# A change to a kernel

A Trainium2 kernel in raw Bass. Each change is traced through the code before it is run; then its result is given, and at the end why.

## The kernel

This version passes the check below. Parts that the changes do not touch are left out, as marked.

~~~python
from contextlib import ExitStack
import numpy as np
import concourse.bass as bass
from concourse import mybir
ALU = mybir.AluOpType
ACT = mybir.ActivationFunctionType
F32 = mybir.dt.float32
BF16 = mybir.dt.bfloat16
I32 = mybir.dt.int32
AX_X = mybir.AxisListType.X
P = 128
HALF = 4
W4 = HALF * P
HP = P // 2
QP = P // 4
# ... lines 16 to 22 stand in the diff
MB = 4
LAGB = 3
# ... lines 25 to 27 left out
def nth(i, part=1, of=1):
    return of * i + part
def build(nc, x, wqkv, wba, wo, ln1, ln2, w1, b1, w2, b2, gate_t, ecb, wd, sh_gu, sh_down,
          c_ident, c_incl, c_after, c_level, c_eye, c_restart, c_slot, out):
    B, T, D = x.shape
    H = wo.shape[1]
    F = w1.shape[1]
    FB = F // P
    E = gate_t.shape[1]
    I = HP
    EG = E // NG
    HALVES = H // HALF
    STEPS = T // P
    TILES = B * STEPS
    GROUPS = TILES * HALVES
    CHUNKS = TILES // CHUNK
# ... lines 44 to 64 left out
    with ExitStack() as ctx:
        def sb(name, shape, dt=F32):
            return ctx.enter_context(nc.sbuf_tensor(name, shape, dt))
        def ps(name):
            return ctx.enter_context(nc.psum_tensor(name, [P, W4], F32))
        def dram(name, shape, dt=F32):
            return nc.dram_tensor(name, shape, dt, kind="Internal").ap()
# ... lines 72 to 84 left out
        ident = sb("ident", [P, P])
        incl = sb("incl", [P, P])
        after = sb("after", [P, P])
        level = sb("level", [P, P])
# ... lines 89 to 96 stand in the diff
        xn = sb("xn", [P, TILES, P])
        stat = sb("stat", [P, TILES, 6])
# ... lines 99 to 102 left out
        beta = sb("beta", [P, TILES, H])
        la = sb("la", [P, TILES, H])
        dec = sb("dec", [P, 3, TILES, H])
# ... lines 106 to 111 stand in the diff
        place = [0]
        def here(n):
            at = place[0]
            place[0] += n
            assert place[0] <= REGION, place[0]
            return region[:, at:at + n]
        n0 = here(2 * CHUNK * P).rearrange("p (a j d) -> p a j d", a=2, j=CHUNK)
        xnT = here(CHUNK * P).rearrange("p (j d) -> p j d", j=CHUNK)
        nTc = here(CHUNK * P).rearrange("p (j d) -> p j d", j=CHUNK)
        place[0] = KEEP
# ... lines 122 to 127 stand in the diff
        sfc = here(NT * E).rearrange("p (t e) -> p t e", t=NT)
        gmx = here(NT * NG).rearrange("p (t e) -> p t e", t=NT)
# ... lines 130 to 157 left out
        row = sb("row", [P, TILES, TOPK], I32)
# ... lines 159 to 183 left out
        qk = sb("qk", [P, 2, 2, W4])
        ssq = sb("ssq", [P, 2 * HALF])
        rn = sb("rn", [P, 3, 2 * HALF])
# ... lines 187 to 201 stand in the diff
        blkP = sb("blkP", [NQ, BASE, BASE])
        base = sb("base", [P, 2, HALVES, HALF, P])
        blocks_dram = dram("blocks_scratch", (NK, H, BASE, BASE))
        inverted_dram = dram("inverted_scratch", (NK, 2 * H, BASE * BASE))
        Wt = sb("Wt", [P, 2, W4])
        Tm = sb("Tm", [P, W4])
        Qm = sb("Qm", [P, W4])
        S = sb("S", [P, B, H, P])
        R = sb("R", [P, W4])
        U = sb("U", [P, W4])
        OT = sb("OT", [P, 2, W4])
# ... lines 213 to 224 left out
        psA = [ps("psA0"), ps("psA1")]
        psB = [ps("psB0"), ps("psB1")]
# ... lines 227 to 229 left out
        psLM = [psM, psL]
        Z0 = CHUNK * E
        def sem(name):
            return ctx.enter_context(nc.semaphore(name))
# ... lines 234 to 236 left out
        constants_ready = sem("constants_ready")
        passed = sem("passed")
        x_in = [sem(f"x_in{k}") for k in range(CHUNKS)]
# ... lines 240 to 285 left out
        hats_ready = sem("hats_ready")
        kdec_ready = sem("kdec_ready")
# ... lines 288 to 307 stand in the diff
        W_done = sem("W_done")
        T_ready = sem("T_ready")
        W_ready = sem("W_ready")
# ... lines 311 to 365 left out
        def heads(t, n=HALF):
            return t.rearrange("p (h d) -> p h d", h=n)
        def along(t, n):
            return t.unsqueeze(len(t.shape)).to_broadcast([*t.shape, n])
        def across(t, n):
            return t.unsqueeze(1).to_broadcast([t.shape[0], n, t.shape[1]])
        def tile(s):
            return s // 2
# ... lines 374 to 382 left out
        def alive(s, total=GROUPS):
            return 0 <= s < total
# ... lines 385 to 393 left out
        def _(sp):
# ... lines 395 to 401 left out
                sp.dma_start(nT[:, t % 4, :], nT_dram[t]).then_inc(nT_in[t % 4], 16)
# ... lines 403 to 415 stand in the diff
                    sp.dma_start(blocks_dram[k].rearrange("h j i -> j h i"),
                                 MA[c, r:r + 2, :, 0, c].rearrange("j g h i -> j (g h) i")).then_inc(blocks_out, 16)
# ... lines 418 to 420 left out
            def inverses_in_place(t):
                sp.wait_ge(block_steps, nth(t, 2 * BASE, 2 * BASE))
                for a in range(2):
                    sp.dma_start(inverted_dram[:, a * H:(a + 1) * H, :],
# ... lines 425 to 431 stand in the diff
                                 inverted_dram[k].rearrange("n (j i) -> j n i", j=BASE)).then_inc(base_ready, 16)
# ... lines 433 to 490 left out
            for c in range(1, CHUNKS):
# ... lines 492 to 494 left out
            sp.dma_start(b2_sb[:], b2.partition_broadcast(P)).then_inc(weights, 16)
            sp.dma_start(ecb_sb[:], ecb.partition_broadcast(P)).then_inc(weights, 16)
            spill_nT(0)
# ... lines 498 to 504 stand in the diff
                t = tile(s - 2)
# ... lines 506 to 510 left out
                for f in finals_at(s - 2):
# ... lines 512 to 517 stand in the diff
                    if q is not None:
                        load_experts(q)
# ... lines 520 to 523 left out
                if s + 1 < CHUNKS:
                    spill_nT(s + 1)
                if s == min(3, CHUNKS):
                    sp.wait_ge(n0_turned, CHUNKS)
                    sp.wait_ge(logits_done, CHUNKS)
                    sp.wait_ge(nT_out, 16 * CHUNKS)
# ... lines 530 to 535 left out
                    load_rows(nb)
                if qa is not None:
# ... lines 538 to 543 stand in the diff
                    store_s(ft)
                for f in finals_at(s + 1):
# ... lines 546 to 553 left out
        def _(pe):
            def chunk_T(c):
# ... lines 556 to 559 left out
                for j in range(CHUNK):
                    last = nc.tensor.transpose(psB[j // HALF][:, (j % HALF) * P:(j % HALF + 1) * P], xn[:, c * CHUNK + j, :], ident[:])
                last.then_inc(xn_turned, 1)
                for j in range(CHUNK):
                    last = nc.tensor.transpose(psC[j // HALF][:, (j % HALF) * P:(j % HALF + 1) * P], n0[:, c % 2, j, :], ident[:])
                last.then_inc(n0_turned, 1)
# ... lines 566 to 572 stand in the diff
                last.then_inc(logits_done, 1)
                pe.wait_ge(nTc_ready, nth(c, 2, 2))
                for j in range(CHUNK):
                    last = nc.tensor.matmul(bank[:, Z0 + j * NZ:Z0 + (j + 1) * NZ], nTc[:, j, :], wba_sb[:], start=True, stop=True)
                last.then_inc(z_done, 1)
            def cum(c):
                pe.wait_ge(logalpha_ready, nth(c))
                bank = psLM[c % 2]
                n = CHUNK * H
                rhs = la[:, c * CHUNK:(c + 1) * CHUNK, :].rearrange("p t h -> p (t h)")
                nc.tensor.matmul(bank[:, Z0:Z0 + n], ones[:], rhs, start=True, stop=True)
                nc.tensor.matmul(bank[:, Z0 + 2 * n:Z0 + 3 * n], incl[:], rhs, start=True, stop=True)
# ... lines 585 to 591 stand in the diff
                nc.tensor.matmul(psM[:, 0:E], onesb[:], chosen[:, 17 + TILES - 1, :], start=False, stop=True).then_inc(counts_done, 1)
            def ranks(hh):
# ... lines 594 to 599 left out
                nc.tensor.matmul(psM[:, 0:NT * E], earlier[:], chosen[:, 17 + hh * NT:17 + (hh + 1) * NT, :].rearrange("p t e -> p (t e)"),
                                 start=False, stop=True).then_inc(ranks_done, 1)
            def begin():
                pe.wait_ge(early_weights, n_early)
                pe.wait_ge(constants_ready, 2)
# ... lines 605 to 608 left out
            def project(s, what, bank):
                half = s % 2
                return nc.tensor.matmul(psA[bank][:], nT[:, tile(s) % 4, :],
                                        wqkv_sb[:, what, half * W4:(half + 1) * W4], start=True, stop=True)
            def project_qk(s):
                pe.wait_ge(nT_in[tile(s) % 4], nth(tile(s) // 4, 16, 16))
                if alive(s - 1):
                    pe.wait_ge(MA_ready, nth(s - 1, 1, 2))
                project(s, 0, 0).then_inc(q_done, 1)
                if alive(s - 1):
                    pe.wait_ge(MA_ready, nth(s - 1, 2, 2))
# ... lines 620 to 623 left out
            def turn_hat(which, bank):
                for h in range(HALF):
                    last = nc.tensor.transpose(psA[bank][:, h * P:(h + 1) * P], hat[:, which, h * P:(h + 1) * P], ident[:])
                return last
            def turn_kq(s):
                pe.wait_ge(hats_ready, nth(s, 1, 2))
                pe.wait_ge(k_ready, nth(s))
                turn_hat(0, 1).then_inc(k_turned, 1)
# ... lines 632 to 649 stand in the diff
                    nc.tensor.matmul(psA[part][:, j * 2 * P:j * 2 * P + P], kT[:, r, c], kT[:, r, c], start=True, stop=True)
                    last = nc.tensor.matmul(psA[part][:, j * 2 * P + P:(j + 1) * 2 * P], kT[:, r, c], qT[:, c], start=True, stop=True)
                last.then_inc(products_done, 1)
            def first_P(s):
                pe.wait_ge(base_ready, nth(tile(s), 16 * NK, 16 * NK))
                if alive(s - 1):
                    pe.wait_ge(W_ready, nth(s - 1, NW, NW))
                for h in range(HALF):
                    last = nc.tensor.matmul(psB[0][:, h * P:(h + 1) * P], MA[:, s % 4, h, 0, :], base[:, 0, s % 2, h, :], start=True, stop=True)
                last.then_inc(P_done, 1)
            def first_T(s):
# ... lines 661 to 664 left out
                last.then_inc(T_done, 1)
            def second_P(s):
                pe.wait_ge(T_ready, nth(s, 1, 2))
# ... lines 668 to 673 left out
            def second_T(s):
                pe.wait_ge(Q_ready, nth(s, 2, NL))
                pe.wait_ge(W_ready, nth(s, 1, NW))
# ... lines 677 to 681 left out
                last.then_inc(T_done, 1)
            def last_P(s):
                pe.wait_ge(T_ready, nth(s, 2, 2))
                pe.sem_inc(passed, 1)
# ... lines 686 to 689 left out
            def last_W(s):
                pe.wait_ge(Q_ready, nth(s, NL, NL))
                pe.wait_ge(W_ready, nth(s, NW - 1, NW))
                pe.sem_inc(passed, 1)
# ... lines 694 to 708 left out
            def rec_U(s):
                pe.wait_ge(R_ready, nth(s))
                pe.wait_ge(W_ready, nth(s, NW, NW))
# ... lines 712 to 792 left out
            def fin_T(t):
                pe.wait_ge(h0_ready, nth(t))
                nc.tensor.transpose(psL[:, 384:512], h0[:], ident[:]).then_inc(h0_turned, 1)
# ... lines 796 to 808 left out
            for s in range(NSLOTS):
# ... lines 810 to 878 left out
                if qb is not None:
# ... lines 880 to 887 stand in the diff
                    last_W(bs)
# ... lines 889 to 897 left out
        def _(act):
            def use_exp_and_ln():
                act.preload_act_table_set("natural_log_exp_and_others")
# ... lines 901 to 909 left out
            def chunk_nT(c):
# ... lines 911 to 914 left out
                for k in range(2):
                    nc.scalar.activation(nTc[:, k * HALF:(k + 1) * HALF, :], heads(psC[k][:]), ACT.Identity,
                                         bias=ln1_sb[:, 1:2], scale=ln1_sb[:, 0:1]).then_inc(nTc_ready, 1)
            def begin():
# ... lines 919 to 924 left out
                if CHUNKS > 1:
                    chunk_n0(1)
            def zero_rows(part, of):
                act.wait_ge(zeros_ready, 1)
                for i in range(part * ZEROS // of, (part + 1) * ZEROS // of):
                    act.dma_start(xs_dram[i * ZR:(i + 1) * ZR, :].rearrange("(p n) d -> p (n d)", p=P), zeros).then_inc(zeroed, 16)
            def gate_exps(c):
# ... lines 932 to 934 left out
                nc.scalar.activation(ez, zm, ACT.Exp, scale=-1.0).then_inc(expz_ready, 1)
                act.wait_ge(clamped, nth(c))
                sc = scores[:, c * CHUNK:(c + 1) * CHUNK, :]
# ... lines 938 to 943 stand in the diff
                bank = psLM[c % 2]
                n = CHUNK * H
                ts = slice(c * CHUNK, (c + 1) * CHUNK)
                nc.scalar.activation(dec[:, 0:2, ts, :], bank[:, Z0 + 2 * n:Z0 + 4 * n].rearrange("p (j t h) -> p j t h", j=2, t=CHUNK),
                                     ACT.Exp, scale=-1.0).then_inc(decays_ready, 1)
                nc.scalar.activation(dec[:, 2, ts, :], bank[:, Z0:Z0 + n].rearrange("p (t h) -> p t h", t=CHUNK), ACT.Exp, scale=-1.0).then_inc(decays_ready, 1)
# ... lines 950 to 955 stand in the diff
                if alive(s - 2):
                    act.wait_ge(hats_ready, nth(s - 2, 2, 2))
                nc.scalar.activation(qk[:, p, 0, :], psA[0][:], ACT.Silu).then_inc(q_ready, 1)
# ... lines 959 to 961 left out
                nc.scalar.activation(qk[:, p, 1, :], psA[1][:], ACT.Silu).then_inc(k_ready, 1)
# ... lines 963 to 968 left out
            def silu_v(s):
# ... lines 970 to 972 left out
                nc.scalar.activation(v[:, s % 4, :], psA[0][:], ACT.Silu).then_inc(v_ready, 1)
            def copy_kT(s):
                act.wait_ge(k_turned, nth(s))
# ... lines 976 to 988 stand in the diff
                               psB[0][0:HP, HALF * HP:W4].rearrange("p (h d) -> p h d", h=HALF)).then_inc(W_ready, 1)
# ... lines 990 to 994 left out
            def rec_OT(s):
# ... lines 996 to 998 left out
                nc.scalar.copy(OT[:, s % 2, :], psC[0][:]).then_inc(OT_ready, 1)
            def moe_xT(q):
                act.wait_ge(xs_turned, nth(q))
                nc.scalar.copy(xsT.rearrange("p j d -> p (j d)"), psM[:]).then_inc(xsT_ready, 1)
            def moe_silu(q):
                act.wait_ge(gu_done, nth(q))
                nc.scalar.activation(sgl, heads(psM[:])[:, :, 0:I], ACT.Silu).then_inc(sgl_ready, 1)
            def moe_y(q):
# ... lines 1007 to 1009 left out
                nc.scalar.copy(ey[:, q % 2].rearrange("p j d -> p (j d)"), psM[:]).then_inc(ey_ready, 1)
            def shared_xT(p):
                act.wait_ge(shx_turned, nth(p))
                nc.scalar.copy(shx[:].rearrange("p j d -> p (j d)"), psM[:, 0:2 * P]).then_inc(shx_ready, 1)
# ... lines 1014 to 1016 left out
            def shared_y(p):
# ... lines 1018 to 1020 left out
                nc.scalar.copy(shy[:].rearrange("p j d -> p (j d)"), psM[:, 0:2 * P]).then_inc(shy_ready, 1)
            def fin_gelu(t):
# ... lines 1023 to 1025 left out
                for k in range(FB):
                    nc.scalar.activation(gel[:, k, :], psL[:, k * P:(k + 1) * P], ACT.Gelu,
                                         bias=b1_sb[:, k:k + 1]).then_inc(gelu_ready, 1)
# ... lines 1029 to 1034 left out
            for s in range(NSLOTS):
# ... lines 1036 to 1056 left out
                if s + 1 < CHUNKS:
# ... lines 1058 to 1067 left out
                    moe_xT(qb)
                if c:
# ... lines 1070 to 1077 stand in the diff
                    decay_exps(s - 1)
                if s + 2 < CHUNKS:
                    chunk_n0(s + 2)
                if s < 2:
                    zero_rows(s, 2)
# ... lines 1083 to 1091 left out
        def _(dve):
            def begin():
                nc.vector.memset(ones[:], 1.0)
# ... lines 1095 to 1103 stand in the diff
                chunk_xn(0)
                nc.vector.memset(zeros, 0.0).then_inc(zeros_ready, 1)
                if CHUNKS > 1:
                    chunk_xn(1)
                chunk_xnT(0)
                chunk_clamp(0)
# ... lines 1110 to 1115 stand in the diff
                dve.wait_ge(x_in[c], 32)
                for j in range(CHUNK):
# ... lines 1118 to 1123 left out
            def chunk_xn(c):
                dve.wait_ge(rstd_ready, nth(c, 2, 6))
                for j in range(CHUNK):
                    t = c * CHUNK + j
                    nc.vector.tensor_scalar(xn[:, t, :], xn[:, t, :], mv[:, t, 0:1], r1[:, t:t + 1],
                                            ALU.subtract, ALU.mult).then_inc(xn_ready, 1)
            def chunk_xnT(c):
# ... lines 1131 to 1133 left out
                for k in range(2):
                    nc.vector.tensor_copy(xnT[:, k * HALF:(k + 1) * HALF, :], heads(psB[k][:])).then_inc(xnT_ready, 1)
            def chunk_clamp(c):
                bank = psLM[c % 2]
# ... lines 1138 to 1142 left out
                nc.vector.tensor_scalar(nz, zp[:, :, H:NZ], -1.0, 0.0, ALU.mult, ALU.max).then_inc(z_ready, 1)
                nc.vector.tensor_scalar(zm[:, :, 0:H], zp[:, :, 0:H], -80.0, None, ALU.max).then_inc(z_ready, 1)
                dve.wait_ge(z_ready, nth(c, 2, 3))
                nc.vector.scalar_tensor_tensor(zm[:, :, H:NZ], nz, 2.0, zp[:, :, H:NZ], ALU.mult, ALU.add).then_inc(z_ready, 1)
                nc.vector.tensor_scalar(scores[:, c * CHUNK:(c + 1) * CHUNK, :].rearrange("p t e -> p (t e)"), bank[:, 0:Z0],
                                        -80.0, None, ALU.max).then_inc(clamped, 1)
            def gates(c):
                dve.wait_ge(expz_ready, nth(c))
                nc.vector.tensor_scalar(ez, ez, 1.0, None, ALU.add).then_inc(sigmoid_ready, 1)
                dve.wait_ge(sigmoid_ready, nth(c, 1, 2))
                nc.vector.reciprocal(beta[:, c * CHUNK:(c + 1) * CHUNK, :], ez[:, :, 0:H]).then_inc(sigmoid_ready, 1)
            def gates_end(c):
# ... lines 1155 to 1160 stand in the diff
                    ins.then_inc(routed, 1)
                    done[0] += 1
                    dve.wait_ge(routed, done[0])
                def choose(val, thr, k, n, m, mask, dst):
# ... lines 1165 to 1170 left out
                    step(nc.vector.tensor_reduce(cnt, g, AX_X, ALU.add))
                    step(nc.vector.tensor_tensor_scan(run[:, 0:NT * n], mask, eq[:, 0:NT * n], 0.0, ALU.mult, ALU.add))
                    step(nc.vector.tensor_tensor(u, u, cnt.unsqueeze(2).to_broadcast([P, NT, n]), ALU.add))
                    step(nc.vector.scalar_tensor_tensor(u, u, k + 0.5, q, ALU.is_lt, ALU.mult))
                    step(nc.vector.tensor_tensor(dst, u, g, ALU.add))
                def groups_scored(hh):
# ... lines 1177 to 1179 left out
                    dve.wait_ge(exps_ready, (hh + 1) * CHUNKS // RH)
# ... lines 1181 to 1205 left out
                def running():
# ... lines 1207 to 1215 left out
                    dve.sem_inc(seen_ready, 1)
                def laid_out():
                    dve.wait_ge(counts_done, 1)
                    step(nc.vector.tensor_scalar(ni[:, 0:E], psM[:, 0:E], float(P - 1), None, ALU.add))
                    dve.sem_inc(counts_taken, 1)
# ... lines 1221 to 1228 left out
                def placed(hh):
# ... lines 1230 to 1233 left out
                    dve.sem_inc(ranks_taken, 1)
# ... lines 1235 to 1238 left out
                    if hh == RH - 1:
                        nc.vector.tensor_scalar(row[:], posk[:, :, 0:TOPK], 1.0, None, ALU.subtract).then_inc(rows_ready, 1)
                return groups_scored, groups_chosen, experts_chosen, running, laid_out, placed
            gt_groups = sb("gt_groups", [P, NT, NG])
            def shares(k):
                nc.vector.tensor_tensor(pick, posm, along(posk[:, :, k], E), ALU.is_equal).then_inc(shares_ready, 1)
                dve.wait_ge(shares_ready, nth(k, 1, 3))
                nc.vector.tensor_tensor(weighed, pick, scores, ALU.mult).then_inc(shares_ready, 1)
                dve.wait_ge(shares_ready, nth(k, 2, 3))
                nc.vector.tensor_reduce(share[:, k, :], weighed, AX_X, ALU.add).then_inc(shares_ready, 1)
            weighed = comb
            def block_rows(t, which):
                def step(ins, done):
                    ins.then_inc(block_steps, 1)
                    dve.wait_ge(block_steps, nth(t, done, 2 * BASE))
# ... lines 1254 to 1268 left out
            def sums(s):
# ... lines 1270 to 1272 left out
                nc.vector.tensor_reduce(ssq[:], qk2.rearrange("p a (h d) -> p (a h) d", h=HALF), AX_X, ALU.add).then_inc(sums_ready, 1)
            def hats(s):
                dve.wait_ge(norms_ready, nth(s, 2, 3))
                p = s % 2
                nc.vector.tensor_tensor(heads(hat[:, 0, :]), heads(qk[:, p, 1, :]), along(rn[:, 0, HALF:2 * HALF], P),
                                        ALU.mult).then_inc(hats_ready, 1)
                nc.vector.tensor_tensor(heads(hat[:, 1, :]), heads(qk[:, p, 0, :]), along(rn[:, 0, 0:HALF], P),
                                        ALU.mult).then_inc(hats_ready, 1)
            def copy_Tq(s):
# ... lines 1282 to 1285 left out
                nc.vector.tensor_copy(qT[:], psA[0][:]).then_inc(qT_ready, 1)
            def products(s):
                r = s % 4
                dve.wait_ge(decay_ready, nth(s))
                if alive(s - 4):
# ... lines 1291 to 1297 stand in the diff
                        d.unsqueeze(2).to_broadcast([P, 2, 2, P]), ALU.mult).then_inc(MA_ready, 1)
            def first_Q(s):
                dve.wait_ge(P_done, nth(s, 1, NL))
                if alive(s - 1):
                    dve.wait_ge(W_done, nth(s - 1))
# ... lines 1303 to 1312 stand in the diff
            def second_TW(s):
                dve.wait_ge(T_done, nth(s, 2, 2))
                nc.vector.tensor_copy(heads(Tm[QP:HP, :])[:, :, 0:QP], psB[1][QP:HP, 0:P].rearrange("p (h d) -> p h d", h=HALF)).then_inc(T_ready, 1)
                for at in (0, HP):
                    lo, hi = slice(at, at + QP), slice(at + QP, at + HP)
                    nc.vector.transpose(heads(Wt[lo, s % 2, :])[:, :, hi], psB[1][hi, 0:P].rearrange("p (h d) -> p h d", h=HALF)).then_inc(W_ready, 1)
            def last_Q(s):
                dve.wait_ge(P_done, nth(s, NL, NL))
                nc.vector.tensor_scalar(Qm[HP:P, 0:W4 // 2], psB[0][HP:P, 0:W4 // 2], -1.0, None,
                                        ALU.mult).then_inc(Q_ready, 1)
# ... lines 1323 to 1342 left out
            def moe_h(q):
                dve.wait_ge(sgl_ready, nth(q))
                nc.vector.tensor_tensor(eh, heads(psM[:])[:, :, I:2 * I], sgl, ALU.mult).then_inc(eh_ready, 1)
# ... lines 1346 to 1348 left out
            def shared_h(p):
                dve.wait_ge(shs_ready, nth(p))
                nc.vector.tensor_tensor(shh[:], psM[:].rearrange("p (j d) -> p j d", j=2)[:, :, P:2 * P], shh[:], ALU.mult).then_inc(shh_ready, 1)
# ... lines 1352 to 1354 left out
            def fin_norm(t):
# ... lines 1356 to 1358 left out
                nc.vector.tensor_tensor(x1[:], psL[:, 256:384], xn[:, t, :], ALU.add).then_inc(x1_ready, 1)
# ... lines 1360 to 1362 left out
                dve.sem_inc(passed, 1)
                nc.vector.bn_aggr(fmv[:], fstat[:]).then_inc(x1stats_ready, 1)
            def fin_h0(t):
                dve.wait_ge(x1rstd_ready, nth(t, 2, 2))
                nc.vector.tensor_scalar(h0[:], x1[:], fmv[:, 0:1], frstd[:, 1:2], ALU.subtract, ALU.mult).then_inc(h0_ready, 1)
            def fin_hT(t):
                dve.wait_ge(h0_turned, nth(t))
                nc.vector.tensor_scalar(hT2[:], psL[:, 384:512], ln2_sb[:, 0:1], ln2_sb[:, 1:2], ALU.mult, ALU.add).then_inc(hT_ready, 1)
            def fin_s(t):
# ... lines 1372 to 1375 left out
                nc.vector.tensor_tensor(fs[:, t % 2, :], psL[:, 256:384], x1b[:], ALU.add).then_inc(s_ready, 1)
            def fin_out(t):
# ... lines 1378 to 1380 left out
                nc.vector.tensor_tensor(fy, sres[:, t % 4, :], gsil[:, t % 2, :], ALU.mult).then_inc(y_ready, 1)
# ... lines 1382 to 1384 left out
                nc.vector.tensor_tensor(fo[:, t % 2, :], fy, xres[:, t % 4, :], ALU.add).then_inc(out_ready, 1)
            def mixing(t):
# ... lines 1387 to 1391 left out
                for k in range(TOPK):
                    nc.vector.scalar_tensor_tensor(m, gath[:, t % 4, k, :], share[:, k, t:t + 1],
                                                   m if k else gath[:, t % 4, TOPK, :], ALU.mult, ALU.add).then_inc(mixed, 1)
# ... lines 1395 to 1398 left out
            for s in range(NSLOTS):
# ... lines 1400 to 1473 left out
                if blocks:
                    block_rows(bt, range(12, BASE - 1))
                if s + 2 < CHUNKS:
# ... lines 1477 to 1482 stand in the diff
                    groups_scored(0)
# ... lines 1484 to 1498 left out
        def _(pool):
            def begin():
                pool.wait_ge(constants_ready, 2)
# ... lines 1502 to 1504 left out
            def chunk_rsqrt(c):
# ... lines 1506 to 1510 left out
                nc.gpsimd.tensor_scalar(r0[:], var, EPS, None, ALU.add).then_inc(rstd_ready, 1)
# ... lines 1512 to 1514 left out
                nc.gpsimd.tensor_tensor(r0[:], var, r1[:, ts], ALU.mult).then_inc(rstd_ready, 1)
                pool.wait_ge(rstd_ready, nth(c, 3, 6))
                nc.gpsimd.tensor_tensor(r0[:], r0[:], r1[:, ts], ALU.mult).then_inc(rstd_ready, 1)
                pool.wait_ge(rstd_ready, nth(c, 4, 6))
                nc.gpsimd.tensor_scalar(r0[:], r0[:], EPS, None, ALU.add).then_inc(rstd_ready, 1)
                pool.wait_ge(rstd_ready, nth(c, 5, 6))
                nc.gpsimd.tensor_tensor(r2[:, ts], r0[:], nhalf[:], ALU.pow).then_inc(rstd_ready, 1)
            def scatter(i):
# ... lines 1523 to 1526 left out
                nc.gpsimd.indirect_dma_start(xs_dram, bass.IndirectOffsetOnAxis(row[:, t, k:k + 1], 0), xn[:, t, :], None).then_inc(scattered, 16)
            def gather(t):
# ... lines 1529 to 1534 left out
                for k in range(TOPK):
                    nc.gpsimd.indirect_dma_start(gath[:, t % 4, k, :], None, ys_dram, bass.IndirectOffsetOnAxis(row[:, t, k:k + 1], 0)).then_inc(gathered[t % 4], 16)
            def fin_rsqrt(t):
                pool.wait_ge(x1stats_ready, nth(t, 2, 2))
                pool.sem_inc(passed, 1)
                nc.gpsimd.tensor_scalar(frstd[:, 0:1], fmv[:, 1:2], EPS, None, ALU.add).then_inc(x1rstd_ready, 1)
                pool.wait_ge(x1rstd_ready, nth(t, 1, 2))
                nc.gpsimd.tensor_tensor(frstd[:, 1:2], frstd[:, 0:1], nhalf[:, 0:1], ALU.pow).then_inc(x1rstd_ready, 1)
            def norms(s):
                half = s % 2
                hs = slice(half * HALF, (half + 1) * HALF)
                pool.wait_ge(sums_ready, nth(s))
                if tile(s) % CHUNK == 0:
# ... lines 1548 to 1550 left out
                    if s % 2 == 0:
                        ts = slice(tile(s), tile(s) + CHUNK)
                        nc.gpsimd.tensor_tensor(dec[:, 1, ts, :], dec[:, 1, ts, :], beta[:, ts, :], ALU.mult).then_inc(beta_folded, 1)
# ... lines 1554 to 1556 left out
                pool.sem_inc(passed, 1)
                nc.gpsimd.tensor_scalar(rn[:, 1, :], ssq[:], L2EPS, None, ALU.add).then_inc(norms_ready, 1)
# ... lines 1559 to 1561 left out
                nc.gpsimd.tensor_tensor(rn[:, 2, HALF:2 * HALF], rn[:, 0, HALF:2 * HALF], dec_of(1, s), ALU.mult).then_inc(norms_ready, 1)
                pool.wait_ge(norms_ready, nth(s, 3, 3))
            def scale_qT(s):
                pool.wait_ge(qT_ready, nth(s))
# ... lines 1566 to 1568 left out
                nc.gpsimd.tensor_tensor(qgT[:, s % 4, :], qT[:], Eb[:, s % 2, :], ALU.mult).then_inc(qgT_ready, 1)
            def scale_k(s):
                if alive(s - 4):
# ... lines 1572 to 1596 stand in the diff
                    pool.wait_ge(s_ready, nth(t - 1))
                nc.gpsimd.tensor_tensor(x1b[:], x1[:], b2_sb[:], ALU.add).then_inc(x1b_ready, 1)
            begin()
            for s in range(NSLOTS):
# ... lines 1601 to 1606 left out
                if f:
# ... lines 1608 to 1614 stand in the diff
                    gather(t)
                for i in mine[0:most]:
# ... lines 1617 to 1627 stand in the diff
                    scatter(i)
def kernel(**inputs):
    import concourse.bacc as bacc
    from concourse.bass_utils import run_bass_kernel_spmd
    a = {k.replace("L0_attn_", "a_").replace("L0_ffn_", "f_"): np.asarray(v) for k, v in inputs.items()}
    D = a["a_x"].shape[-1]
    H = a["a_Wb"].shape[1]
    F = a["a_W1"].shape[1]
    E, two_i, _ = a["f_experts_gate_up"].shape
    I = two_i // 2
# ... lines 1638 to 1644 stand in the diff
    wd[1, :, I:2 * I, P:] = a["f_experts_down"].transpose(0, 2, 1)
    nt = min(RT, tiles)
    restart = np.concatenate([np.arange(nt * E) % E != 0, np.arange(nt * NG) % NG != 0]).astype(np.float32)
    arrays = dict(
        x=a["a_x"],
        wqkv=put(np.stack([a["a_Wq"], a["a_Wk"], a["a_Wv"]], 1)),
        wba=put(np.concatenate([a["a_Wb"], a["a_Wa"]], 1)),
        wo=put(a["a_Wo"].reshape(H, P, D).transpose(1, 0, 2)),
        ln1=put(np.stack([a["a_ln1_w"], a["a_ln1_b"]], 1)),
        ln2=put(np.stack([a["a_ln2_w"], a["a_ln2_b"]], 1)),
# ... lines 1655 to 1678 left out
~~~

## The check

Each version is built for the chip and then run in the instruction-level simulator with its race detector on. The run must end, and the outputs must be finite and agree with the reference within bounds. A version can fail by a data race, a semaphore race, a deadlock, NaN or inf, wrong values, a read of memory that it has not written, or a refusal by the build. The simulator fills memory that was never written with NaN and refuses most reads of bytes that still belong to an earlier tile. The race detector takes semaphore waits and drains, with what follows from them, as order. Queue order serves between TensorE's matmuls and transposes, except in the row-tile case below; on another engine it does not order a compute instruction's write after an earlier compute instruction's read, whatever the distance. It also counts as data races, when nothing orders them, two engines on one PSUM bank and 32-partition quadrant, reads included; two matmuls from different row tiles of one tiling mode into one bank and quadrant; and two Pool instructions in which different Q7 cores both read or both write the same 16 partitions, the cores being counted from each operand's start partition. A wait on an engine's compute instruction covers its earlier compute instructions. Most reads of SBUF or PSUM bytes last written under another tensor's name are refused, padding included.

## Change 1, to the kernel above

~~~diff
--- before.py
+++ after.py
@@ -16,7 +16,7 @@
 EPS = 1e-5
 L2EPS = 1e-6
 BASE = 16
-BIG = 30000.0
+BIG = 1e9
 NG, KG, TOPK, SCALE = 8, 4, 6, 2.5
 CHUNK = 8
 RT = 16
@@ -89,8 +89,6 @@
         eye = sb("eye", [NQ, BASE, BASE])
         ones = sb("ones", [P, P])
         nhalf = sb("nhalf", [P, 2 * HALF])
-        identb = sb("identb", [P, P], BF16)
-        below = sb("below", [P, P], BF16)
         onesb = sb("onesb", [P, P], BF16)
         earlier = sb("earlier", [P, P], BF16)
         slot_ids = sb("slot_ids", [P, 2])
@@ -106,6 +104,7 @@
         nT = sb("nT", [P, 4, P])
         nT_dram = dram("nT_scratch", (TILES, P, P))
         E_dram = dram("E_scratch", (TILES, H * P))
+        C_dram = dram("C_scratch", (TILES, H * P))
         REGION = 7424
         KEEP = 4736
         region = sb("region", [P, REGION])
@@ -122,6 +121,7 @@
         zm = here(CHUNK * NZ).rearrange("p (t z) -> p t z", t=CHUNK)
         ez = here(CHUNK * NZ).rearrange("p (t z) -> p t z", t=CHUNK)
         nz = here(CHUNK * H).rearrange("p (t z) -> p t z", t=CHUNK)
+        lb = here(CHUNK * H).rearrange("p (t z) -> p t z", t=CHUNK)
         keep = place[0]
         scores = here(TILES * E).rearrange("p (t e) -> p t e", t=TILES)
         place[0] = 0
@@ -187,15 +187,14 @@
         hat = sb("hat", [P, 2, W4])
         Eb = sb("Eb", [P, 2, W4])
         erow = sb("erow", [CHUNK * H, P])
+        crow = sb("crow", [CHUNK * H, P])
         qk2 = hat[:, 0:2, :]
         v = sb("v", [P, 4, W4])
         kdec = sb("kdec", [P, 4, W4])
         kT = sb("kT", [P, 4, W4])
         qT = sb("qT", [P, W4])
         qgT = sb("qgT", [P, 4, W4])
-        rhsD = sb("rhsD", [P, W4])
-        expD = sb("expD", [P, W4])
-        decay = sb("decay", [P, W4])
+        decay = sb("decay", [P, 2, W4])
         MA = sb("MA", [P, 4, HALF, 2, P])
         blkM = sb("blkM", [NQ, BASE, BASE])
         blkT = sb("blkT", [NQ, 2, BASE, BASE])
@@ -288,20 +287,22 @@
         cumT_done = sem("cumT_done")
         erow_ready = sem("erow_ready")
         erow_out = sem("erow_out")
+        bias_ready = sem("bias_ready")
+        logb_ready = sem("logb_ready")
+        crow_out = sem("crow_out")
+        crow_ready = sem("crow_ready")
         E_in = [sem(f"E_in{k}") for k in range(2)]
+        C_in = [sem(f"C_in{k}") for k in range(2)]
         beta_folded = sem("beta_folded")
         k_turned = sem("k_turned")
         q_turned = sem("q_turned")
         kT_ready = sem("kT_ready")
         qT_ready = sem("qT_ready")
         qgT_ready = sem("qgT_ready")
-        rhsD_ready = sem("rhsD_ready")
-        D_done = sem("D_done")
-        expD_ready = sem("expD_ready")
+        masked = sem("masked")
         decay_ready = sem("decay_ready")
         products_done = sem("products_done")
         MA_ready = sem("MA_ready")
-        diagonal_set = sem("diagonal_set")
         P_done = sem("P_done")
         Q_ready = sem("Q_ready")
         T_done = sem("T_done")
@@ -403,13 +404,21 @@
             def spill_E(c):
                 sp.wait_ge(erow_ready, nth(c))
                 sp.dma_start(E_dram[c * CHUNK:(c + 1) * CHUNK, :].rearrange("t (h i) -> (t h) i", h=H), erow[:]).then_inc(erow_out, 16)
+            def spill_C(c):
+                sp.wait_ge(crow_ready, nth(c))
+                sp.dma_start(C_dram[c * CHUNK:(c + 1) * CHUNK, :].rearrange("t (h i) -> (t h) i", h=H), crow[:]).then_inc(crow_out, 16)
+            def load_C(s):
+                sp.wait_ge(crow_out, nth(tile(s) // CHUNK, 16, 16))
+                if alive(s - 2):
+                    sp.wait_ge(MA_ready, nth(s - 2, 2, 2))
+                sp.dma_start(decay[:, s % 2, :], C_dram[tile(s), (s % 2) * W4:(s % 2 + 1) * W4].partition_broadcast(P)).then_inc(C_in[s % 2], 16)
             def load_E(s):
                 sp.wait_ge(erow_out, nth(tile(s) // CHUNK, 16, 16))
                 if alive(s - 2):
                     sp.wait_ge(qgT_ready, nth(s - 2))
                 sp.dma_start(Eb[:, s % 2, :], E_dram[tile(s), (s % 2) * W4:(s % 2 + 1) * W4].partition_broadcast(P)).then_inc(E_in[s % 2], 16)
             def blocks_to_partitions(t):
-                sp.wait_ge(diagonal_set, nth(2 * t + 1))
+                sp.wait_ge(MA_ready, nth(2 * t + 1, 2, 2))
                 r = (2 * t) % 4
                 for k in range(NK):
                     c = slice(k * BASE, (k + 1) * BASE)
@@ -425,7 +434,7 @@
                                  blkT[:, a].rearrange("q j i -> q (j i)")).then_inc(inverted_out, 16)
                 sp.wait_ge(inverted_out, nth(t, 32, 32))
                 if alive(t - 1):
-                    sp.wait_ge(T_done, nth(2 * (t - 1) + 1, 1, 2))
+                    sp.wait_ge(T_ready, nth(2 * (t - 1) + 1, 1, 2))
                 for k in range(NK):
                     c = slice(k * BASE, (k + 1) * BASE)
                     sp.dma_start(base[c, :, :, :, c].rearrange("j a g h i -> j (a g h) i"),
@@ -498,7 +507,9 @@
             for t in range(min(4, TILES)):
                 load_nT(t)
             spill_E(0)
+            spill_C(0)
             for k in range(2):
+                load_C(k)
                 load_E(k)
             for s in range(NSLOTS):
                 even = s % 2 == 0
@@ -512,6 +523,8 @@
                     store(f)
                 if blocks:
                     blocks_to_partitions(t)
+                if s >= 1 and alive(s + 1):
+                    load_C(s + 1)
                 if pb is not None:
                     store_batch(pb)
                 for q in (na, nb):
@@ -538,6 +551,7 @@
                     store_batch(qa)
                 if 2 <= s < CHUNKS + 1:
                     spill_E(s - 1)
+                    spill_C(s - 1)
                 if alive(s + 2):
                     load_E(s + 2)
                 if not even and alive(ft, TILES) and s >= LAGF:
@@ -566,7 +580,8 @@
             def chunk_z(c):
                 pe.wait_ge(xnT_ready, nth(c, 2, 2))
                 if c >= 2:
-                    pe.wait_ge(erow_ready, nth(c - 2))
+                    pe.wait_ge(crow_ready, nth(c - 2))
+                    pe.wait_ge(bias_ready, nth(c - 2))
                 bank = psLM[c % 2]
                 for j in range(CHUNK):
                     last = nc.tensor.matmul(bank[:, j * E:(j + 1) * E], xnT[:, j, :], gate_sb[:], start=True, stop=True)
@@ -585,7 +600,8 @@
                 nc.tensor.matmul(bank[:, Z0 + 3 * n:Z0 + 4 * n], after[:], rhs, start=True, stop=True).then_inc(cum_done, 1)
                 nc.tensor.matmul(bank[0:n, 0:P], rhs, incl[:], start=True, stop=True).then_inc(cumT_done, 1)
             def counts():
-                pe.wait_ge(erow_ready, CHUNKS)
+                pe.wait_ge(crow_ready, CHUNKS)
+                pe.wait_ge(bias_ready, CHUNKS)
                 pe.wait_ge(seen_ready, 1)
                 pe.wait_ge(clamped, RH)
                 nc.tensor.matmul(psM[:, 0:E], onesb[:], seenA[:, 16 + TILES - 1, :], start=True, stop=False)
@@ -632,18 +648,10 @@
                 pe.wait_ge(hats_ready, nth(s, 2, 2))
                 pe.wait_ge(v_ready, nth(s))
                 turn_hat(1, 0).then_inc(q_turned, 1)
-            def decays(s):
-                pe.wait_ge(rhsD_ready, nth(s))
-                pe.wait_ge(qT_ready, nth(s))
-                nc.tensor.matmul(psA[0][:], after[:], rhsD[:], start=True, stop=False)
-                for h in range(HALF):
-                    last = nc.tensor.matmul(psA[0][:, h * P:(h + 1) * P], identb[:], below[:], start=False,
-                                            stop=h == HALF - 1)
-                last.then_inc(D_done, 1)
             def products(s, part):
                 if part == 0:
                     pe.wait_ge(kT_ready, nth(s))
-                    pe.wait_ge(expD_ready, nth(s))
+                    pe.wait_ge(qT_ready, nth(s))
                 r = s % 4
                 for j in range(2):
                     c = slice((2 * part + j) * P, (2 * part + j + 1) * P)
@@ -880,8 +888,6 @@
                     moe_hT(qb)
                 if s == SCAT0 - 1:
                     ranks(0)
-                if a:
-                    decays(s)
                 if sp_ is not None:
                     shared_Y(sp_)
                 if b:
@@ -938,6 +944,9 @@
                 nc.scalar.activation(sc, sc, ACT.Exp, scale=-1.0).then_inc(exps_ready, 1)
                 act.wait_ge(sigmoid_ready, nth(c, 1, 2))
                 nc.scalar.activation(la[:, c * CHUNK:(c + 1) * CHUNK, :], ez[:, :, H:NZ], ACT.Ln).then_inc(logz_ready, 1)
+                if c:
+                    act.wait_ge(bias_ready, nth(c - 1))
+                nc.scalar.activation(lb, ez[:, :, 0:H], ACT.Ln).then_inc(logb_ready, 1)
             def decay_exps(c):
                 act.wait_ge(cum_done, nth(c))
                 act.wait_ge(cumT_done, nth(c))
@@ -950,6 +959,9 @@
                 if c:
                     act.wait_ge(erow_out, nth(c - 1, 16, 16))
                 nc.scalar.activation(erow[:], bank[0:n, 0:P], ACT.Exp, scale=-1.0).then_inc(erow_ready, 1)
+                if c:
+                    act.wait_ge(crow_out, nth(c - 1, 16, 16))
+                nc.scalar.copy(crow[:], bank[0:n, 0:P]).then_inc(crow_ready, 1)
             def silu_qk(s):
                 p = s % 2
                 act.wait_ge(q_done, nth(s))
@@ -976,13 +988,16 @@
                 if alive(s - 4):
                     act.wait_ge(KS_done, nth(s - 4))
                 nc.scalar.copy(kT[:, s % 4, :], psA[1][:]).then_inc(kT_ready, 1)
-            def exp_D(s):
-                if s % 2 == 0:
-                    use_exp_and_ln()
-                act.wait_ge(D_done, nth(s))
-                if alive(s - 1):
-                    act.wait_ge(decay_ready, nth(s - 1))
-                nc.scalar.activation(expD[:], psA[0][:], ACT.Exp, scale=-1.0).then_inc(expD_ready, 1)
+            def exp_D(t):
+                use_exp_and_ln()
+                if t % CHUNK == 0:
+                    act.wait_ge(bias_ready, nth(t // CHUNK))
+                for half in range(2):
+                    act.wait_ge(masked, nth(2 * t + half))
+                    for h in range(HALF):
+                        row = decay[:, half, h * P:(h + 1) * P]
+                        last = nc.scalar.activation(row, row, ACT.Exp, bias=la[:, t, half * HALF + h:half * HALF + h + 1], scale=-1.0)
+                    last.then_inc(decay_ready, 1)
             def last_W(s):
                 act.wait_ge(W_done, nth(s))
                 nc.scalar.copy(heads(Wt[0:HP, s % 2, :])[:, :, HP:P],
@@ -1070,8 +1085,8 @@
                     rec_OT(cs)
                 if qb is not None:
                     moe_silu(qb)
-                if a:
-                    exp_D(s)
+                if a and s % 2 == 0:
+                    exp_D(tile(s))
                 if 1 <= s < CHUNKS:
                     gate_exps(s)
                 if 2 <= s < CHUNKS + 1:
@@ -1095,9 +1110,7 @@
                 nc.vector.memset(nhalf[:], -0.5)
                 nc.vector.memset(onesb[:], 1.0)
                 dve.wait_ge(early_weights, n_early)
-                nc.vector.tensor_copy(identb[:], ident[:])
-                nc.vector.tensor_tensor(earlier[:], incl[:], ident[:], ALU.subtract)
-                nc.vector.tensor_scalar(below[:], incl[:], -BIG, BIG, ALU.mult, ALU.add).then_inc(constants_ready, 2)
+                nc.vector.tensor_tensor(earlier[:], incl[:], ident[:], ALU.subtract).then_inc(constants_ready, 2)
                 chunk_stats(0)
                 if CHUNKS > 1:
                     chunk_stats(1)
@@ -1110,6 +1123,7 @@
                 nc.vector.memset(base[:].rearrange("p a g h i -> p (a g h i)"), 0.0)
                 gates(0)
                 gates_end(0)
+                decay_bias(0)
                 nc.vector.memset(chosen[:, 0:17, :].rearrange("p t e -> p (t e)"), 0.0)
                 nc.vector.memset(seenA[:, 0:16, :].rearrange("p t e -> p (t e)"), 0.0)
             def chunk_stats(c):
@@ -1155,6 +1169,13 @@
                 dve.wait_ge(logz_ready, nth(c))
                 ts = slice(c * CHUNK, (c + 1) * CHUNK)
                 nc.vector.tensor_tensor(la[:, ts, :], la[:, ts, :], nz, ALU.add).then_inc(logalpha_ready, 1)
+            def decay_bias(c):
+                dve.wait_ge(crow_ready, nth(c))
+                dve.wait_ge(logb_ready, nth(c))
+                n = CHUNK * H
+                nc.vector.tensor_tensor(la[:, c * CHUNK:(c + 1) * CHUNK, :],
+                                        psLM[c % 2][:, Z0 + 2 * n:Z0 + 3 * n].rearrange("p (t h) -> p t h", t=CHUNK),
+                                        lb, ALU.subtract).then_inc(bias_ready, 1)
             def router():
                 done = [0]
                 def step(ins):
@@ -1291,7 +1312,7 @@
                     dve.wait_ge(OT_done, nth(s - 4))
                 for part in range(2):
                     dve.wait_ge(products_done, nth(s, part + 1, 2))
-                    d = decay[:, part * 2 * P:(part + 1) * 2 * P].rearrange("p (h i) -> p h i", h=2)
+                    d = decay[:, s % 2, part * 2 * P:(part + 1) * 2 * P].rearrange("p (h i) -> p h i", h=2)
                     nc.vector.tensor_tensor(
                         MA[:, r, 2 * part:2 * part + 2, :, :],
                         psA[part][:].rearrange("p (h a i) -> p h a i", h=2, a=2),
@@ -1303,10 +1324,11 @@
                 nc.vector.tensor_tensor(heads(Qm[:]), heads(psB[0][:]), across(level[:], HALF), ALU.mult).then_inc(Q_ready, 1)
             def first_TW(s):
                 dve.wait_ge(T_done, nth(s, 1, 2))
-                nc.vector.tensor_copy(Tm[:], psB[1][:]).then_inc(T_ready, 1)
+                nc.vector.tensor_tensor(Tm[:], psB[1][:], base[:, 0, s % 2].rearrange("p h d -> p (h d)"), ALU.add).then_inc(T_ready, 1)
                 if alive(s - 2):
                     dve.wait_ge(U_done, nth(s - 2))
-                nc.vector.transpose(Wt[:, s % 2, :], psB[1][:]).then_inc(W_ready, 1)
+                dve.wait_ge(T_ready, nth(s, 1, 2))
+                nc.vector.transpose(Wt[:, s % 2, :], Tm[:]).then_inc(W_ready, 1)
             def second_Q(s):
                 dve.wait_ge(P_done, nth(s, 2, NL))
                 nc.vector.tensor_scalar(Qm[:, 0:P], psB[0][:, 0:P], -1.0, None, ALU.mult).then_inc(Q_ready, 1)
@@ -1477,6 +1499,8 @@
                     chunk_xn(s + 2)
                 if a:
                     products(s)
+                if 2 <= s < CHUNKS + 1:
+                    decay_bias(s - 1)
                 if 1 <= s < CHUNKS:
                     gates(s)
                 if s == 3:
@@ -1572,25 +1596,11 @@
                     pool.wait_ge(dS_done, nth(s - 4))
                 nc.gpsimd.tensor_tensor(heads(kdec[:, s % 4, :]), heads(qk[:, s % 2, 1, :]),
                                         along(rn[:, 2, HALF:2 * HALF], P), ALU.mult).then_inc(kdec_ready, 1)
-            def rhs_D(s):
-                half = s % 2
-                if alive(s - 1):
-                    pool.wait_ge(D_done, nth(s - 1))
-                nc.gpsimd.tensor_tensor(heads(rhsD[:]), across(incl[:], HALF),
-                                        along(la[:, tile(s), half * HALF:(half + 1) * HALF], P), ALU.mult).then_inc(rhsD_ready, 1)
-            def beta_decay(s):
-                half = s % 2
-                pool.wait_ge(expD_ready, nth(s))
-                if alive(s - 1):
-                    pool.wait_ge(MA_ready, nth(s - 1, 2, 2))
-                nc.gpsimd.tensor_tensor(heads(decay[:]), heads(expD[:]),
-                                        along(beta[:, tile(s), half * HALF:(half + 1) * HALF], P), ALU.mult).then_inc(decay_ready, 1)
-            def diagonal(s):
-                m = MA[:, s % 4, :, 0, :]
-                pool.wait_ge(MA_ready, nth(s, 2, 2))
-                pool.sem_inc(passed, 1)
-                nc.gpsimd.affine_select(out=m, in_=m, compare_op=ALU.not_equal, fill=1.0, base=0,
-                                        pattern=[[0, HALF], [-1, P]], channel_multiplier=1).then_inc(diagonal_set, 1)
+            def causal(s):
+                d = heads(decay[:, s % 2, :])
+                pool.wait_ge(C_in[s % 2], nth(s // 2, 16, 16))
+                nc.gpsimd.affine_select(out=d, in_=d, compare_op=ALU.is_ge, fill=BIG, base=0,
+                                        pattern=[[0, HALF], [1, P]], channel_multiplier=-1).then_inc(masked, 1)
             def fin_bias(t):
                 pool.wait_ge(x1_ready, nth(t))
                 if t:
@@ -1608,7 +1618,6 @@
                     fin_rsqrt(ft)
                 if a:
                     norms(s)
-                    rhs_D(s)
                 if f:
                     fin_bias(ft)
                 for t in coming[0:1]:
@@ -1617,11 +1626,12 @@
                     scatter(i)
                 if s + 2 < CHUNKS:
                     chunk_rsqrt(s + 2)
+                if a and s % 2 == 0:
+                    causal(s)
+                    causal(s + 1)
                 if a:
                     scale_qT(s)
                     scale_k(s)
-                    beta_decay(s)
-                    diagonal(s)
                 for t in coming[1:2]:
                     gather(t)
                 for i in mine[most:]:
@@ -1638,7 +1648,7 @@
     tiles = a["a_x"].shape[0] * a["a_x"].shape[1] // P
     put = np.ascontiguousarray
     i, j = np.arange(P)[:, None], np.arange(P)[None, :]
-    level = ((i == j) * 1.0 - ((i // (2 * BASE) == j // (2 * BASE)) & (i // BASE > j // BASE))).astype(np.float32)
+    level = (-1.0 * ((i // (2 * BASE) == j // (2 * BASE)) & (i // BASE > j // BASE))).astype(np.float32)
     wd = np.zeros((2, E, P, 2 * P), np.float32)
     wd[:, :, :, 0:P] = a["f_experts_gate_up"].transpose(0, 2, 1)
     wd[0, :, 0:I, P:] = a["f_experts_down"].transpose(0, 2, 1)
~~~

### Trace

1. The diff, hunk by hunk.
   - Constants: `BIG` becomes 1e9. `identb`, `below`, `rhsD`, `expD` go. `C_dram`, `lb` (64 columns per partition of `region` if H=8) and `crow` come. `decay` becomes `[P, 2, W4]`.
   - Semaphores: `bias_ready`, `logb_ready`, `crow_out`, `crow_ready`, `C_in`, `masked` come. `rhsD_ready`, `D_done`, `expD_ready`, `diagonal_set` go.
   - SP: `spill_C`, `load_C`. `blocks_to_partitions` waits on `MA_ready`. The `base` load waits on `T_ready`.
   - PE: `chunk_z` and `counts` wait on `crow_ready` and `bias_ready`. `decays` is removed. `products` waits on `qT_ready`.
   - ACT: `gate_exps` gains a wait and an `Ln` into `lb`. `decay_exps` gains a copy into `crow`. `exp_D` works per tile, in place on `decay`.
   - DVE: `decay_bias` overwrites `la`. `first_TW` adds `base` and transposes `Tm`.
   - Pool: `causal` replaces `rhs_D`, `beta_decay` and `diagonal`.
   - Host: `level` loses its identity part.

2. The values in `decay`. `crow` holds the row-wise running sum C_i of `la` (`matmul(bank[0:n, 0:P], rhs, incl[:])`), broadcast by `load_C`. `causal` keeps i - p >= 0 and fills 1e9 elsewhere. `exp_D` computes exp(-C_i + bias), where the bias is C_j - `lb` and `lb` = ln(1+exp(-z)), that is -ln beta. The result is beta_j·exp(C_j - C_i), and exp(-1e9) gives 0. This matches the removed product of `expD` and `beta`. No non-finite value arises.

3. Who writes `decay` before each read? `load_C(0)` and `load_C(1)` follow `spill_C(0)` and wait on `crow_out`. `causal` waits on `C_in[s % 2]` at 16·(s//2)+16, `exp_D` on `masked`, and `products` on `decay_ready`. The reload waits on `MA_ready` at 2·(s-2)+2, after both products have read that half. Slot 2 needs C for s=3, issued by SP in slot 2 behind `MA_ready(1)`, which DVE made in slot 1. That chain closes.

4. Is `la` overwritten while PE still reads it? `decay_bias(c)` waits on `crow_ready`. ACT issues that after `act.wait_ge(cum_done, nth(c))` and the `cumT_done` wait, so the `cum` matmuls have finished. The same wait puts every ACT read of the bank in `decay_exps` before the DVE read, and `chunk_z(c+2)` waits on both `crow_ready` and `bias_ready`. There is no bank conflict here.

5. The inverse. `level` now keeps only the off-diagonal sub-block, so the diagonal of `MA` drops out of `Qm`, and the identity contribution returns as `+ base` in `first_TW`. The `base` reload waits on `T_ready`, which covers that DVE read. The transpose waits on `T_ready` for `Tm`. The Trainium skill (VectorE page) says its DRAIN does not make a same-engine read-after-write safe, so that wait is required, and it is present. Lines of `block_rows` are not printed, so its use of the diagonal cannot be settled.

6. The waits across ACT and DVE. `nth(i)` is i+1. ACT's slot order in the last ACT hunk is:
   `if 1 <= s < CHUNKS: gate_exps(s)`, then `if 2 <= s < CHUNKS + 1: decay_exps(s - 1)`.
   DVE's slot order is `products(s)`, then `if 2 <= s < CHUNKS + 1: decay_bias(s - 1)`, then `if 1 <= s < CHUNKS: gates(s)`.
   The c=0 trip is in `begin`: DVE runs `gates(0)`, `gates_end(0)`, `decay_bias(0)`. The loop's `decay_exps` starts at 1, so chunk 0's call belongs to the unprinted opening of ACT. After it `bias_ready` = 1.

7. Slot 1. ACT's `gate_exps(1)` waits on `sigmoid_ready`, from DVE's `gates(1)`. DVE has no `decay_bias` in this slot, so `gates(1)` is reached. Then `act.wait_ge(bias_ready, nth(0))` needs 1, which is there. `lb` is rewritten after its read. The trip passes.

8. Slot 2, if CHUNKS is at least 3. Can ACT leave `gate_exps(2)`?
   - It waits `act.wait_ge(sigmoid_ready, nth(c, 1, 2))` = 5. The fifth increment is the `ez + 1` step of `gates(2)` on DVE.
   - DVE reaches `gates(2)` only after `decay_bias(1)`, whose first line is `dve.wait_ge(crow_ready, nth(1))` = 2.
   - The second `crow_ready` increment is the copy in `decay_exps(1)`, which ACT issues in slot 2 after `gate_exps(2)`.
   - ACT waits on DVE, and DVE waits on a later ACT instruction. Both queues are in order, so neither moves.
   - A second cycle lies in the same function: `act.wait_ge(bias_ready, nth(1))` = 2 needs `decay_bias(1)`, which needs the same later `crow_ready`.
   - The old code had no such edge: `gates(2)` followed `products(2)` directly, and `decay_exps(1)` needed nothing from later DVE work.

9. Is CHUNKS at least 3? The shapes are not printed. With CHUNKS = 2, `gate_exps` and `gates` run only for s=1, and `decay_bias(1)` in slot 2 meets `decay_exps(1)` with nothing between, so no cycle would exist. The code points to more:
   - SP waits for all logits at `s == min(3, CHUNKS)`, and DVE starts `groups_scored(0)` at `s == 3`, just after `gates(3)`. This timing suits four chunks.
   - `chunk_n0(s + 2)`, `chunk_xn(s + 2)` and `chunk_rsqrt(s + 2)` are dead for two chunks.
   - `RT = 16` with `ranks(hh)`, and `hh == RH - 1` closing the routing, indicate more than 16 tiles, hence more than two chunks of eight.
   Four chunks is the likely shape, and the cycle is then certain.

10. Does another fault come first? In slots 0 and 1 the riskiest overwrite is ACT's next `Exp` into `ez` after the `Ln` into `lb` has read it. For chunk 1, `exp_D(0)` waits `bias_ready` = 1, and `decay_bias(0)` waited on `logb_ready`, so it is ordered. In `exp_D`, each head's in-place `Exp` touches its own 128 columns, and the increment on the last one covers the earlier ones. No earlier fault appears in the printed lines.

11. Weighing. The data path, the `decay` double buffer and the bank order all close. The slot 2 cycle among `gate_exps(2)`, `gates(2)`, `decay_bias(1)` and `decay_exps(1)` does not depend on schedule, only on at least three chunks. The forecast is that ACT and DVE stop there for ever.

Verdict before the run: it deadlocks (chance of passing: 6 in 100).

### Result

The version deadlocked.

~~~text
DeadlockException: Deadlock detected!
simulate(): machine quiescent with 7 timeline(s) still parked — deadlock:
  Core 0: ACT waits for DVE, DVE waits for ACT.
  Core 0: ACT is stuck at I-14008 (Activation, kernel.py:946): sigmoid_ready (Sem127) is 4 and must be >= 5. DVE I-16955 (TensorScalarPtr, kernel.py:1165) would add 1, but comes 2 instructions after I-16952, where DVE is stuck; 3 more instructions would add to it.
  Core 0: DVE is stuck at I-16952 (EventSemaphore, just before kernel.py:1176): crow_ready (Sem166) is 1 and must be >= 2. ACT I-14018 (TensorCopy, kernel.py:964) would add 1, but comes 6 instructions after I-14008, where ACT is stuck; 2 more instructions would add to it.
  Core 0: PL is stuck at I-23466 (EventSemaphore, just before kernel.py:1582): sums_ready (Sem156) is 3 and must be >= 4. DVE I-16970 (TensorReduce, kernel.py:1294) would add 1, but comes 11 instructions after I-16952, where DVE is stuck; 60 more instructions would add to it.
  Core 0: SP is stuck at I-134 (DMACopy, kernel.py:406): erow_ready (Sem161) is 1 and must be >= 2. ACT I-14016 (Activation, kernel.py:961) would add 1, but comes 5 instructions after I-14008, where ACT is stuck; 2 more instructions would add to it.
  Core 0: PE is stuck at I-5549 (EventSemaphore, just before kernel.py:587): crow_ready (Sem166) is 1 and must be >= 2. ACT I-14018 (TensorCopy, kernel.py:964) would add 1, but comes 6 instructions after I-14008, where ACT is stuck; 2 more instructions would add to it.
~~~

## Trying a fix

Step 8 found it: ACT lacks `sigmoid_ready` 5 (is 4) in `gate_exps(2)`, DVE lacks `crow_ready` 2 (is 1) in `decay_bias(1)`. Only running `decay_exps(1)` before `gate_exps(2)` breaks both cycles; moving `decay_bias` behind `gates` leaves the `lb` one.

~~~diff
--- before.py
+++ after.py
@@ -1088,8 +1088,8 @@
                 if a and s % 2 == 0:
                     exp_D(tile(s))
+                if 2 <= s < CHUNKS + 1:
+                    decay_exps(s - 1)
                 if 1 <= s < CHUNKS:
                     gate_exps(s)
-                if 2 <= s < CHUNKS + 1:
-                    decay_exps(s - 1)
                 if s + 2 < CHUNKS:
                     chunk_n0(s + 2)
~~~

ACT now supplies `crow_ready` 2, so `decay_bias(1)` and `gates(2)` can run and `bias_ready` reaches 2. PE's stop in `chunk_z(3)` shows `cum(1)` likely already behind it, hence no new wait on `gate_exps(2)`. In slot 2 both functions use the same table set; they touch different buffers. The remaining risks are left-out lines: router temporaries over `lb`, PSUM users after chunk 3, and the diagonal in `block_rows`. They weigh less than the closed cycle. Chance of passing: 80 in 100.

The patched version passed the check.

The pass confirms that the swap removes both cycles and uncovers no further fault that the check sees; the patched version was not run on a chip. It cures the fault and gives up no part of the change, only the chance for `gate_exps(s)` to run ahead of `decay_exps(s - 1)` and its waits. "Only" in the cause is too strong: `decay_bias` after `gates`, with two `lb` buffers, would break both too.

## Why change 1 failed

The rule is that an in-order queue cannot give an increment that stands behind an instruction which needs something the waiter issues later. The Trainium skill (PSUM page) calls the ScalarE and VectorE queues strict FIFO, so a chip would hang too (not run). Before the change the same ACT order was harmless, because no DVE wait on `crow_ready` stood before `gates` and `gate_exps` waited on no `bias_ready`.

The trace in hindsight. Step 8 decided it, with the exact pair of waits. Step 9 inferred the shape: "Four chunks is the likely shape". The message settles it: `crow_ready` is 1 with three increments still to come, and `sigmoid_ready` is 4 with four to come, which gives 4 and 8, that is, four chunks. Step 6 placed chunk 0's `decay_exps` in left-out lines; `crow_ready` at 1 confirms that it ran. The `block_rows` doubt in step 5 could not be settled by the failing run, which stopped before any output could be compared; the patched version keeps that code, and its outputs agree with the reference.

To carry over. When a change adds a wait on one in-order engine for another engine's output, compare both engines' issue order, within the slot, across slots and through any third engine between them, and check that the awaited increment does not stand behind an instruction that needs something the waiter issues later.
